# Row-maximum pass of the attention scores on VectorE: where the fused add-and-max writes its elementwise result

A Trainium2 kernel in raw Bass, reviewed for correctness before it was run.

## The reference

~~~python
import numpy as np
import jax
import jax.numpy as jnp
def _softmax(x, axis=-1):
    return jax.nn.softmax(x, axis=axis)
def _gelu(x):
    return jax.nn.gelu(x, approximate=True)
def _silu(x):
    return jax.nn.silu(x)
def _sigmoid(x):
    return jax.nn.sigmoid(x)
def _layernorm(x, axis=-1, eps=1e-05):
    m = jnp.mean(x, axis=axis, keepdims=True)
    v = jnp.var(x, axis=axis, keepdims=True)
    return (x - m) / jnp.sqrt(v + eps)
def _scatter_add(tgt, idx, src, axis=0):
    return tgt.at[idx].add(src)
def _segment_sum(src, seg, n):
    return jax.ops.segment_sum(src, seg, n)
kernel_name = 'mk_sandwich_d1_jaxref_r8_9dc564'
def setup_inputs(seed: int=0):
    np.random.seed(seed)
    _w = jnp.asarray
    def _L0_attn_setup():
        import jax, jax.numpy as jnp
        import numpy as np
        D_MODEL = 128
        NHEAD = 16
        D_K = D_MODEL // NHEAD
        MAX_REL = 128
        key = jax.random.key(seed)
        ks = jax.random.split(key, 6)
        B, S = (4, 256)
        s = 1.0 / np.sqrt(D_MODEL)
        x = jax.random.normal(ks[0], (B, S, D_MODEL), dtype=jnp.float32)
        W_qkv = jax.random.normal(ks[1], (D_MODEL, 3 * D_MODEL), dtype=jnp.float32) * s
        b_qkv = jnp.zeros((3 * D_MODEL,), dtype=jnp.float32)
        W_out = jax.random.normal(ks[2], (D_MODEL, D_MODEL), dtype=jnp.float32) * s
        b_out = jnp.zeros((D_MODEL,), dtype=jnp.float32)
        rel_bias = jax.random.normal(ks[3], (2 * MAX_REL + 1, NHEAD), dtype=jnp.float32) * 0.02
        return {'x': x, 'W_qkv': W_qkv, 'b_qkv': b_qkv, 'W_out': W_out, 'b_out': b_out, 'rel_bias': rel_bias}
    _L0_attn_in = _L0_attn_setup()
    def _L0_ffn_setup():
        import jax, jax.numpy as jnp
        import numpy as np
        D_IN, D_HID = (128, 512)
        def _ternary(key, shape):
            return jax.random.randint(key, shape, -1, 2).astype(jnp.float32)
        def _tlin(x, w, s):
            return jnp.einsum('bsi,oi->bso', x, w) * s
        key = jax.random.key(seed)
        ks = jax.random.split(key, 12)
        inv = lambda fan: 1.0 / np.sqrt(fan).astype(np.float32)
        return {'x': jax.random.normal(ks[0], (4, 256, D_IN), dtype=jnp.float32), 'w1_w': _ternary(ks[1], (D_HID, D_IN)), 'w1_s': jax.random.uniform(ks[2], (D_HID,), dtype=jnp.float32) * inv(D_IN), 'w2_w': _ternary(ks[3], (D_HID, D_IN)), 'w2_s': jax.random.uniform(ks[4], (D_HID,), dtype=jnp.float32) * inv(D_IN), 'h1_w': _ternary(ks[5], (D_HID, D_HID)), 'h1_s': jax.random.uniform(ks[6], (D_HID,), dtype=jnp.float32) * inv(D_HID), 'h2_w': _ternary(ks[7], (D_HID, D_HID)), 'h2_s': jax.random.uniform(ks[8], (D_HID,), dtype=jnp.float32) * inv(D_HID), 'w3_w': _ternary(ks[9], (D_IN, D_HID)), 'w3_s': jax.random.uniform(ks[10], (D_IN,), dtype=jnp.float32) * inv(D_HID)}
    _L0_ffn_in = _L0_ffn_setup()
    _d = {'L0_attn_x': _L0_attn_in['x'], 'L0_attn_W_qkv': _L0_attn_in['W_qkv'], 'L0_attn_b_qkv': _L0_attn_in['b_qkv'], 'L0_attn_W_out': _L0_attn_in['W_out'], 'L0_attn_b_out': _L0_attn_in['b_out'], 'L0_attn_rel_bias': _L0_attn_in['rel_bias'], 'L0_ffn_w1_w': _L0_ffn_in['w1_w'], 'L0_ffn_w1_s': _L0_ffn_in['w1_s'], 'L0_ffn_w2_w': _L0_ffn_in['w2_w'], 'L0_ffn_w2_s': _L0_ffn_in['w2_s'], 'L0_ffn_h1_w': _L0_ffn_in['h1_w'], 'L0_ffn_h1_s': _L0_ffn_in['h1_s'], 'L0_ffn_h2_w': _L0_ffn_in['h2_w'], 'L0_ffn_h2_s': _L0_ffn_in['h2_s'], 'L0_ffn_w3_w': _L0_ffn_in['w3_w'], 'L0_ffn_w3_s': _L0_ffn_in['w3_s']}
    _x0 = _d['L0_attn_x']
    _d['L0_attn_x'] = jax.random.normal(jax.random.fold_in(jax.random.key(seed), 1), (8, 256, 128), dtype=_x0.dtype)
    del _x0
    return _d
def reference(L0_attn_x, L0_attn_W_qkv, L0_attn_b_qkv, L0_attn_W_out, L0_attn_b_out, L0_attn_rel_bias, L0_ffn_w1_w, L0_ffn_w1_s, L0_ffn_w2_w, L0_ffn_w2_s, L0_ffn_h1_w, L0_ffn_h1_s, L0_ffn_h2_w, L0_ffn_h2_s, L0_ffn_w3_w, L0_ffn_w3_s):
    def _L0_attn_ref(x, W_qkv, b_qkv, W_out, b_out, rel_bias):
        import jax, jax.numpy as jnp
        import numpy as np
        D_MODEL = 128
        NHEAD = 16
        D_K = D_MODEL // NHEAD
        MAX_REL = 128
        B, S, D = x.shape
        qkv = x @ W_qkv + b_qkv
        qkv = qkv.reshape(B, S, 3, NHEAD, D_K)
        q, k, v = (qkv[:, :, 0], qkv[:, :, 1], qkv[:, :, 2])
        scores = jnp.einsum('bihd,bjhd->bhij', q, k) / jnp.sqrt(jnp.float32(D_K))
        idxs = jnp.arange(S)
        rel = jnp.clip(idxs[:, None] - idxs[None, :] + MAX_REL, 0, 2 * MAX_REL)
        bias = rel_bias[rel]
        scores = scores + jnp.transpose(bias, (2, 0, 1))[None]
        attn = jax.nn.softmax(scores, axis=-1)
        out = jnp.einsum('bhij,bjhd->bihd', attn, v).reshape(B, S, D)
        return out @ W_out + b_out
    def _L0_ffn_ref(x, w1_w, w1_s, w2_w, w2_s, h1_w, h1_s, h2_w, h2_s, w3_w, w3_s):
        import jax, jax.numpy as jnp
        import numpy as np
        D_IN, D_HID = (128, 512)
        def _ternary(key, shape):
            return jax.random.randint(key, shape, -1, 2).astype(jnp.float32)
        def _tlin(x, w, s):
            return jnp.einsum('bsi,oi->bso', x, w) * s
        h = jax.nn.silu(_tlin(x, w1_w, w1_s)) * _tlin(x, w2_w, w2_s)
        h = jax.nn.gelu(_tlin(h, h1_w, h1_s), approximate=False)
        h = jax.nn.gelu(_tlin(h, h2_w, h2_s), approximate=False)
        return _tlin(h, w3_w, w3_s)
    x = L0_attn_x
    x = x + _layernorm(_L0_attn_ref(_layernorm(x, axis=-1), L0_attn_W_qkv, L0_attn_b_qkv, L0_attn_W_out, L0_attn_b_out, L0_attn_rel_bias), axis=-1)
    x = x + _layernorm(_L0_ffn_ref(_layernorm(x, axis=-1), L0_ffn_w1_w, L0_ffn_w1_s, L0_ffn_w2_w, L0_ffn_w2_s, L0_ffn_h1_w, L0_ffn_h1_s, L0_ffn_h2_w, L0_ffn_h2_s, L0_ffn_w3_w, L0_ffn_w3_s), axis=-1)
    return x
_drawn_inputs = setup_inputs
def setup_inputs(seed=0):
    import zlib
    import numpy as np
    out = dict(_drawn_inputs(seed))
    spreads = {'L0_attn_b_qkv': (0.0, 0.1), 'L0_attn_b_out': (0.0, 0.1)}
    factors = {'L0_attn_rel_bias': 7.081}
    for name, (base, spread) in spreads.items():
        noise = np.random.default_rng([zlib.crc32(name.encode()), seed]).standard_normal(out[name].shape)
        drawn = base * np.exp(spread * noise) if base else spread * noise
        out[name] = jnp.asarray(drawn.astype(out[name].dtype))
    for name, factor in factors.items():
        out[name] = (out[name] * factor).astype(out[name].dtype)
    return out
~~~

## The kernel before

This version failed with a data race:

~~~text
RaceCondition: Single-core race (core 0)
WRITE(scratch) without proper synchronization with prior op WRITE(scratch) which is DVE instruction #80, but this WRITE is only synchronized with DVE instructions through #78.
Prior Instruction I-528 : DVE TENSOR_TENSOR_REDUCE_ADD_MAX out=[dt.float32@scratch_set:[[256, 128], [1, 256]], dt.float32@mx_set:[[32, 128], [1, 1]]] in=[dt.float32@ms0_set:[[512, 128], [1, 256]], dt.float32@big_set+255:[[8192, 128], [-1, 256]], -340000000000000000000000000000000000000, 1] isa_opcode=174 verify=True op_name=TENSOR_TENSOR_REDUCE_ADD_MAX rd1_en=True subdim=0 shape=CustomDveShape.TTSS imm2=0.0 row=1 perf_max=0 stateful=False 
Current Instruction I-529 : DVE TENSOR_TENSOR_REDUCE_ADD_MAX out=[dt.float32@scratch_set:[[256, 128], [1, 256]], dt.float32@mx_set+1:[[32, 128], [1, 1]]] in=[dt.float32@ms0_set+256:[[512, 128], [1, 256]], dt.float32@big_set+639:[[8192, 128], [-1, 256]], -340000000000000000000000000000000000000, 1] isa_opcode=174 verify=True op_name=TENSOR_TENSOR_REDUCE_ADD_MAX rd1_en=True subdim=0 shape=CustomDveShape.TTSS imm2=0.0 row=1 perf_max=0 stateful=False 
~~~

~~~python
import concourse.bass as bass
from concourse import mybir
from contextlib import ExitStack
F32 = mybir.dt.float32
F32R = mybir.dt.float32r
ALU = mybir.AluOpType
ACT = mybir.ActivationFunctionType
B, S, D = 8, 256, 128
H, DK = 16, 8
HID = 512
P = 128
EPS = 1e-5
TOK = B * S
NT = TOK // P
TPB = S // P
MAX_REL = 128
REL = 2 * MAX_REL + 1
WIN = P + S
EXT = WIN + P - 1
CH = 512
NCH = TOK // CH
TPC = CH // P
NK = HID // P
PAIRS = H // 2
GROUPS = H // 4
HALF = H // 2
PARTS = 4
KROWS = PARTS * DK
VC = DK + 1
PRING = 4
def windows(ap, start, step, count, width):
    return bass.AP(tensor=ap.tensor, offset=ap.offset + start, ap=[list(ap.ap[0]), [step, count], [1, width]])
def reverse(ap):
    n = ap.shape[-1]
    return bass.AP(tensor=ap.tensor, offset=ap.offset + n - 1, ap=[list(ap.ap[0]), [-1, n]])
def reverse_rows(ap):
    (row, m), (_, n) = ap.ap[1], ap.ap[2]
    return bass.AP(tensor=ap.tensor, offset=ap.offset + n - 1, ap=[list(ap.ap[0]), [row, m], [-1, n]])
def build(nc, x, wq, wk, wv, bq, bk, bv, wo, bo, ext, ext_max, w1, s1, w2, s2, h1, h1s, h2, h2s, w3, w3s,
          ident_in, out):
    ctx = ExitStack()
    with ctx:
        def sb(name, shape, dt=F32):
            return ctx.enter_context(nc.sbuf_tensor(name, shape, dt))
        def sem(name):
            return ctx.enter_context(nc.semaphore(name))
        ident = sb("ident", [P, P])
        identr = sb("identr", [P, P], F32R)
        wq_sb = sb("wq_sb", [P, D])
        wk_sb = sb("wk_sb", [P, D])
        wv_sb = sb("wv_sb", [P, D])
        wo_sb = sb("wo_sb", [P, D])
        bq_sb = sb("bq_sb", [P, 2])
        bv_bc = sb("bv_bc", [P, D])
        bo_bc = sb("bo_bc", [P, D])
        w3s_bc = sb("w3s_bc", [P, D])
        xs = sb("xs", [P, NT, D])
        stats = sb("stats", [P, TPC, 6])
        mv = sb("mv", [P, TPC, 2])
        rstd = sb("rstd", [P, TPC])
        mhalf = sb("mhalf", [P, TPC])
        xn = sb("xn", [P, TPC, D])
        xT = sb("xT", [P, CH])
        qk_hi = sb("qk_hi", [P, 2, CH], F32R)
        qk_lo = sb("qk_lo", [P, 2, CH], F32R)
        q_rows = sb("q_rows", [P, 2, HALF, S], F32R)
        k_rows = sb("k_rows", [P, 2, HALF, S], F32R)
        vx = sb("vx", [P, NT, H, VC])
        v_near = sb("v_near", [P, 2, TPB, H, VC])
        big = sb("big", [P, NK * TOK])
        bias_max = big[:, 0:H * WIN].rearrange("p (h c) -> p h c", h=H)
        bias_hi = sb("bias_hi", [P, H, WIN], F32R)
        bias_lo = sb("bias_lo", [P, H, WIN], F32R)
        scratch = sb("scratch", [P, S])
        pad = sb("pad", [P, 1])
        mx = sb("mx", [P, TPB, H])
        mrow = sb("mrow", [HALF, 2, S], F32R)
        ring = sb("ring", [P, PRING * 4 * S])
        probs = ring[:, :].rearrange("p (a k j n) -> p a k j n", a=PRING, k=2, j=2)
        bias_raw = ring[:, 0:2 * 4 * WIN].rearrange("p (a h c) -> p a h c", a=2, h=4)
        oT = big[:, H * WIN:H * WIN + 2 * GROUPS * S].rearrange(
            "p (a g n) -> p a g n", a=2, g=GROUPS)
        qk_f = big[:, H * WIN:H * WIN + 2 * CH].rearrange("p (a n) -> p a n", a=2)
        rsum = sb("rsum", [P, H])
        on = sb("on", [P, TPB, D])
        onT = sb("onT", [P, S])
        y = sb("y", [P, TPB, D])
        z = sb("z", [P, TPB, D])
        zT = sb("zT", [P, TOK])
        w1_sb = sb("w1_sb", [P, HID])
        w2_sb = sb("w2_sb", [P, HID])
        h1_sb = sb("h1_sb", [P, NK, HID])
        h2_sb = sb("h2_sb", [P, NK, HID])
        w3_sb = sb("w3_sb", [P, NK, D])
        hs = sb("hs", [P, 4, NK])
        g0 = big[:, :].rearrange("p (k n) -> p k n", k=NK)
        a1 = ring[:, 0:NK * CH].rearrange("p (k n) -> p k n", k=NK)
        a2 = ring[:, NK * CH:2 * NK * CH].rearrange("p (k n) -> p k n", k=NK)
        gate = sb("gate", [P, 2, CH])
        st = [ctx.enter_context(nc.psum_tensor(f"st{i}", [P, 2, 2 * S], F32)) for i in range(2)]
        ms = [ctx.enter_context(nc.psum_tensor(f"ms{i}", [P, 2, S], F32)) for i in range(2)]
        pv = ctx.enter_context(nc.psum_tensor("pv", [P, 512], F32))
        misc = ctx.enter_context(nc.psum_tensor("misc", [P, 512], F32))
        bank = [st[0][:, 0, :], st[0][:, 1, :], st[1][:, 0, :], st[1][:, 1, :],
                ms[0][:, :, :].rearrange("p a n -> p (a n)"), ms[1][:, :, :].rearrange("p a n -> p (a n)"),
                pv[:, :], misc[:, :]]
        HBANK = ((0, 1, 2, 3), (4, 5, 6, 3))
        q_dram = nc.dram_tensor("q_parts", (2, P, TOK), F32, kind="Internal").ap()
        k_dram = nc.dram_tensor("k_parts", (2, P, TOK), F32, kind="Internal").ap()
        x_in = sem("x_in")
        qkv_w_in = sem("qkv_w_in")
        max_bias_in = sem("max_bias_in")
        raw_in = [sem(f"raw_in{i}") for i in range(2)]
        ffn_w_in = sem("ffn_w_in")
        const_set = sem("const_set")
        psum_zeroed = sem("psum_zeroed")
        identr_set = sem("identr_set")
        bias_hi_set = sem("bias_hi_set")
        bias_lo_set = sem("bias_lo_set")
        dve_order = sem("dve_order")
        var_set = sem("var_set")
        rstd_set = sem("rstd_set")
        xn_set = sem("xn_set")
        xnT_ready = sem("xnT_ready")
        xT_set = sem("xT_set")
        q_ready = sem("q_ready")
        k_ready = sem("k_ready")
        v_ready = sem("v_ready")
        qk_f_set = sem("qk_f_set")
        qk_hi_set = sem("qk_hi_set")
        qk_lo_set = sem("qk_lo_set")
        v_set = sem("v_set")
        parts_out = sem("parts_out")
        rows_in = [sem(f"rows_in{i}") for i in range(2)]
        mrow_in = [sem(f"mrow_in{i}") for i in range(2)]
        ms_ready = sem("ms_ready")
        ms_read = sem("ms_read")
        mT_ready = sem("mT_ready")
        mrow_set = sem("mrow_set")
        st_ready = sem("st_ready")
        exp_done = sem("exp_done")
        pv_ready = sem("pv_ready")
        oT_set = sem("oT_set")
        o_ready = sem("o_ready")
        on_set = sem("on_set")
        onT_ready = sem("onT_ready")
        onT_set = sem("onT_set")
        y_ready = sem("y_ready")
        y_read = sem("y_read")
        y_norm = sem("y_norm")
        x1_set = sem("x1_set")
        v_near_set = sem("v_near_set")
        z_set = sem("z_set")
        zT_ready = sem("zT_ready")
        zT_set = sem("zT_set")
        up_ready = sem("up_ready")
        silu_done = sem("silu_done")
        g0_set = sem("g0_set")
        a1_ready = sem("a1_ready")
        a1_set = sem("a1_set")
        a2_ready = sem("a2_ready")
        a2_set = sem("a2_set")
        y3_ready = sem("y3_ready")
        y3_read = sem("y3_read")
        y3_norm = sem("y3_norm")
        out_set = sem("out_set")
        out_done = sem("out_done")
        block = ctx.enter_context(nc.Block())
        ROW_DMAS = 2 * PARTS
        PARTS_OUT = 4 * 16
        def loop_batches(eng, batch):
            batch(0, 0)
            with eng.Fori(0, (B - 2) // 2) as i:
                batch(i * 2 + 1, 1)
                batch(i * 2 + 2, 0)
            batch(B - 1, 1)
        @block.sync
        def _(sp):
            xv = x.rearrange("(t p) d -> p t d", p=P)
            for c in range(NCH):
                sp.dma_start(xs[:, c * TPC:(c + 1) * TPC, :], xv[:, c * TPC:(c + 1) * TPC, :]).then_inc(x_in, 16)
                if c == 0:
                    for dst, src in ((ident, ident_in), (wq_sb, wq), (wk_sb, wk), (wv_sb, wv), (bq_sb[:, 0:1], bq),
                                     (bq_sb[:, 1:2], bk), (bv_bc, bv.broadcast_to((P, D))),
                                     (wo_sb, wo), (bo_bc, bo.broadcast_to((P, D))),
                                     (w3s_bc, w3s.broadcast_to((P, D)))):
                        sp.dma_start(dst[:, :], src).then_inc(qkv_w_in, 16)
            sp.dma_start(bias_max[:, :, :], bass.AP(tensor=ext_max.tensor, offset=0,
                                                    ap=[[1, P], [EXT, H], [1, WIN]])).then_inc(max_bias_in, 16)
            for g in range(4):
                if g >= 2:
                    sp.wait_ge(bias_hi_set, g - 1)
                    sp.wait_ge(bias_lo_set, g - 1)
                sp.dma_start(bias_raw[:, g % 2, :, :],
                             bass.AP(tensor=ext.tensor, offset=4 * g * EXT,
                                     ap=[[1, P], [EXT, 4], [1, WIN]])).then_inc(raw_in[g % 2], 16)
                if g == 1:
                    with sp.Fori(0, NCH) as c:
                        tok = bass.ds(c * CH, CH)
                        sp.wait_ge(qk_hi_set, c * 2 + 2)
                        sp.dma_start(q_dram[0, :, tok], qk_hi[:, 0, :].bitcast(F32)).then_inc(parts_out, 16)
                        sp.dma_start(k_dram[0, :, tok], qk_hi[:, 1, :].bitcast(F32)).then_inc(parts_out, 16)
                        sp.wait_ge(qk_lo_set, c * 2 + 2)
                        sp.dma_start(q_dram[1, :, tok], qk_lo[:, 0, :].bitcast(F32)).then_inc(parts_out, 16)
                        sp.dma_start(k_dram[1, :, tok], qk_lo[:, 1, :].bitcast(F32)).then_inc(parts_out, 16)
                    sp.wait_ge(parts_out, NCH * PARTS_OUT)
                    sp.wait_ge(const_set, 4)
            def load_rows(b, par, half):
                for c in range(PARTS):
                    r = 2 * 32 * half + DK * c
                    for rows, dram, part in ((q_rows, q_dram, c // 2), (k_rows, k_dram, c % 2)):
                        src = dram[part, 64 * half:64 * (half + 1), bass.ds(b * S, S)]
                        sp.dma_start(rows[r:r + DK, par, :, :].bitcast(F32),
                                     src.rearrange("(t d) n -> d t n", d=DK)).then_inc(rows_in[half], 16)
            def load_mrow(b, par, half):
                sp.wait_ge(mrow_set, b * 2 + 1 + half)
                r = 64 * half + KROWS
                sp.dma_start(q_rows[r:r + 1, par, :, :].bitcast(F32), mrow[:, half, :].bitcast(F32)).then_inc(mrow_in[half], 16)
            for b in range(2):
                for half in range(2):
                    load_rows(b, b, half)
            load_mrow(0, 0, 0)
            def batch(b, par, more=True, ahead=True):
                load_mrow(b, par, 1)
                if ahead:
                    sp.wait_ge(st_ready, b * PAIRS + PAIRS // 2)
                    load_rows(b + 2, par, 0)
                if more:
                    load_mrow(b + 1, 1 - par, 0)
                if ahead:
                    sp.wait_ge(st_ready, b * PAIRS + PAIRS)
                    load_rows(b + 2, par, 1)
            with sp.Fori(0, (B - 2) // 2) as i:
                batch(i * 2, 0)
                batch(i * 2 + 1, 1)
            batch(B - 2, 0, ahead=False)
            batch(B - 1, 1, more=False, ahead=False)
            ov = out.rearrange("(t p) d -> p t d", p=P)
            for dst, src in ((w1_sb[:, :], w1), (w2_sb[:, :], w2), (h1_sb[:, :, :], h1), (h2_sb[:, :, :], h2),
                             (w3_sb[:, :, :], w3), (hs[:, 0, :], s1), (hs[:, 1, :], s2), (hs[:, 2, :], h1s),
                             (hs[:, 3, :], h2s)):
                sp.dma_start(dst, src).then_inc(ffn_w_in, 16)
            with sp.Fori(0, NCH) as c:
                sp.wait_ge(out_set, c + 1)
                sp.dma_start(ov[:, bass.ds(c * TPC, TPC), :], xs[:, bass.ds(c * TPC, TPC), :]).then_inc(out_done, 16)
            sp.wait_ge(out_done, NCH * 16)
        @block.gpsimd
        def _(pool):
            nc.gpsimd.memset(mhalf[:, :], -0.5).then_inc(const_set, 1)
            pool.wait_ge(const_set, 1)
            nc.gpsimd.memset(vx[:, :, :, DK:VC], 1.0).then_inc(const_set, 1)
            for n, r in ((2, KROWS), (3, 64 + KROWS)):
                pool.wait_ge(const_set, n)
                nc.gpsimd.memset(k_rows[r:r + 1, :, :, :].bitcast(F32), 1.0).then_inc(const_set, 1)
            def inv_std(n, width):
                pool.wait_ge(var_set, n)
                nc.gpsimd.tensor_tensor(rstd[:, 0:width], mv[:, 0:width, 1], mhalf[:, 0:width],
                                        ALU.pow).then_inc(rstd_set, 1)
            pool.wait_ge(const_set, 4)
            with pool.Fori(0, NCH) as c:
                inv_std(c + 1, TPC)
            for g in range(4):
                pool.wait_ge(bias_hi_set, g + 1)
                nc.gpsimd.tensor_tensor(bias_lo[:, 4 * g:4 * g + 4, :], reverse_rows(bias_raw[:, g % 2, :, :]),
                                        bias_hi[:, 4 * g:4 * g + 4, :].bitcast(F32),
                                        ALU.subtract).then_inc(bias_lo_set, 1)
            pool.wait_ge(v_set, NCH)
            def keep_near(b, par):
                nc.gpsimd.tensor_copy(v_near[:, par, :, :, :],
                                      vx[:, bass.ds(b * TPB, TPB), :, :]).then_inc(v_near_set, 1)
            keep_near(0, 0)
            keep_near(1, 1)
            def batch(b, par):
                pool.wait_ge(pv_ready, b * GROUPS + GROUPS)
                keep_near(b + 2, par)
                inv_std(b * 2 + NCH + 1, TPB)
                inv_std(b * 2 + NCH + 2, TPB)
            with pool.Fori(0, (B - 2) // 2) as i:
                batch(i * 2, 0)
                batch(i * 2 + 1, 1)
            for b in (B - 2, B - 1):
                inv_std(b * 2 + NCH + 1, TPB)
                inv_std(b * 2 + NCH + 2, TPB)
            with pool.Fori(0, NCH) as c:
                inv_std(c + NCH + 2 * B + 1, TPC)
        @block.vector
        def _(dve):
            nc.vector.memset(pv[:, :], 0.0).then_inc(psum_zeroed, 1)
            dve.wait_ge(qkv_w_in, 160)
            nc.vector.tensor_copy(identr[:, :], ident[:, :]).then_inc(identr_set, 1)
            def hold(semaphore, value):
                dve.wait_ge(semaphore, value)
                nc.vector.memset(pad[0:1, :], 0.0)
            def moments(src, tiles, base):
                for t in range(tiles):
                    last = nc.vector.bn_stats(stats[:, t, :], src(t))
                last.then_inc(dve_order, 1)
                hold(dve_order, base + 1)
                for t in range(tiles):
                    last = nc.vector.bn_aggr(mv[:, t, :], stats[:, t, :])
                last.then_inc(dve_order, 1)
                dve.wait_ge(dve_order, base + 2)
                nc.vector.tensor_scalar(mv[:, 0:tiles, 1], mv[:, 0:tiles, 1], EPS, None, ALU.add).then_inc(var_set, 1)
            def normalize(dst, src, t):
                return nc.vector.tensor_scalar(dst, src, mv[:, t, 0:1], rstd[:, t:t + 1], ALU.subtract, ALU.mult)
            scale = float(1.0 / DK ** 0.5)
            dve.wait_ge(x_in, NCH * 16)
            dve.wait_ge(const_set, 4)
            def chunk(c, first=False):
                tile = lambda t: xs[:, bass.ds(c * TPC + t, 1), :].rearrange("p o d -> p (o d)")
                moments(tile, TPC, c * 2)
                dve.wait_ge(rstd_set, c + 1)
                if not first:
                    dve.wait_ge(xnT_ready, c)
                for t in range(TPC):
                    last = normalize(xn[:, t, :], tile(t), t)
                last.then_inc(xn_set, 1)
                if not first:
                    dve.wait_ge(qk_hi_set, c * 2)
                for i, ready in ((0, q_ready), (1, k_ready)):
                    dve.wait_ge(ready, c + 1)
                    nc.vector.tensor_scalar(qk_f[:, i, :], bank[1 + i], bq_sb[:, i:i + 1], scale if i == 0 else 1.0,
                                            ALU.add, ALU.mult).then_inc(qk_f_set, 1)
                dve.wait_ge(v_ready, c + 1)
                nc.vector.tensor_tensor(
                    vx[:, bass.ds(c * TPC, TPC), :, 0:DK],
                    bank[3].rearrange("p (t h d) -> p t h d", t=TPC, h=H),
                    bv_bc[:, :].rearrange("p (o h d) -> p o h d", o=1, h=H).broadcast_to((P, TPC, H, DK)),
                    ALU.add).then_inc(v_set, 1)
                if not first:
                    dve.wait_ge(parts_out, c * PARTS_OUT)
                for i in range(2):
                    dve.wait_ge(qk_hi_set, c * 2 + (i + 1))
                    nc.vector.tensor_tensor(qk_lo[:, i, :], qk_f[:, i, :], qk_hi[:, i, :].bitcast(F32),
                                            ALU.subtract).then_inc(qk_lo_set, 1)
            chunk(0, first=True)
            with dve.Fori(1, NCH) as c:
                chunk(c)
            dve.wait_ge(max_bias_in, 16)
            def maxima(b, s):
                for it in range(TPB):
                    hold(ms_ready, b * (2 * PAIRS) + (2 * s + it + 1))
                    for k in range(2):
                        h = 2 * s + k
                        col = P - it * P
                        last = nc.vector.tensor_tensor_reduce(
                            out=scratch[:, :], in0=ms[it][:, k, :], in1=reverse(bias_max[:, h, WIN - S - col:WIN - col]), scale=1.0,
                            scalar=-3.4e38, op0=ALU.add, op1=ALU.max, accum_out=mx[:, it, h:h + 1])
                    last.then_inc(ms_read, 1)
            base = 2 * NCH
            def weigh(b, it):
                dve.wait_ge(o_ready, b * TPB + it + 1)
                heads = misc[:, :].rearrange("p (h c) -> p h c", h=H)
                n = b * 6 + base + 1 + it
                nc.vector.reciprocal(rsum[:, :], heads[:, :, DK]).then_inc(dve_order, 1)
                dve.wait_ge(dve_order, n)
                nc.vector.tensor_tensor(
                    on[:, it, :].rearrange("p (h d) -> p h d", h=H), heads[:, :, 0:DK],
                    rsum[:, :].rearrange("p (h o) -> p h o", o=1).broadcast_to((P, H, DK)),
                    ALU.mult).then_inc(on_set, 1)
            def attn_moments(b):
                dve.wait_ge(y_ready, b + 1)
                nc.vector.tensor_tensor(y[:, :, :], misc[:, 0:TPB * D].rearrange("p (t d) -> p t d", t=TPB),
                                        bo_bc[:, :].rearrange("p (o d) -> p o d", o=1).broadcast_to((P, TPB, D)),
                                        ALU.add).then_inc(y_read, 1)
                hold(y_read, b + 1)
                moments(lambda t: y[:, t, :], TPB, b * 6 + base + 2)
            def residual(b, tile):
                dve.wait_ge(rstd_set, b * 2 + NCH + 1)
                for t in range(TPB):
                    last = normalize(y[:, t, :], y[:, t, :], t)
                last.then_inc(y_norm, 1)
                dve.wait_ge(y_norm, b + 1)
                xb = xs[:, bass.ds(b * TPB, TPB), :] if not isinstance(b, int) else xs[:, TPB * b:TPB * b + TPB, :]
                nc.vector.tensor_tensor(xb, xb, y[:, :, :], ALU.add).then_inc(x1_set, 1)
                hold(x1_set, b + 1)
                moments(lambda t: xs[:, bass.ds(b * TPB + t, 1), :].rearrange("p o d -> p (o d)"), TPB,
                        b * 6 + base + 4)
            def second_norm(b):
                dve.wait_ge(rstd_set, b * 2 + NCH + 2)
                if not (isinstance(b, int) and b == 0):
                    dve.wait_ge(zT_ready, b)
                for t in range(TPB):
                    last = normalize(z[:, t, :], xs[:, bass.ds(b * TPB + t, 1), :].rearrange("p o d -> p (o d)"), t)
                last.then_inc(z_set, 1)
            for s in range(PAIRS):
                maxima(0, s)
            def batch(b, par, post=True, more=True):
                for s in range(PAIRS):
                    if post:
                        if s in (2, 3):
                            weigh(b - 1, s - 2)
                        if s == 5:
                            attn_moments(b - 1)
                        if s == 6:
                            residual(b - 1, None)
                        if s == 7:
                            second_norm(b - 1)
                    if more:
                        maxima(b + 1, s)
            batch(0, 0, post=False)
            with dve.Fori(0, (B - 2) // 2) as i:
                batch(i * 2 + 1, 1)
                batch(i * 2 + 2, 0)
            batch(B - 1, 1, more=False)
            weigh(B - 1, 0)
            weigh(B - 1, 1)
            attn_moments(B - 1)
            residual(B - 1, None)
            second_norm(B - 1)
            dve.wait_ge(ffn_w_in, 144)
            with dve.Fori(0, NCH) as c:
                for k in range(NK):
                    dve.wait_ge(silu_done, c * NK + (k + 1))
                    nc.vector.scalar_tensor_tensor(
                        out=g0[:, k, bass.ds(c * CH, CH)], in0=bank[2 * k + 1], scalar=hs[:, 1, k:k + 1],
                        in1=gate[:, k % 2, :], op0=ALU.mult, op1=ALU.mult).then_inc(g0_set, 1)
            base3 = base + 6 * B
            with dve.Fori(0, NCH) as c:
                dve.wait_ge(y3_ready, c + 1)
                yv = xn[:, :, :]
                nc.vector.tensor_tensor(yv, bank[7].rearrange("p (t d) -> p t d", t=TPC),
                                        w3s_bc[:, :].rearrange("p (o d) -> p o d", o=1).broadcast_to((P, TPC, D)),
                                        ALU.mult).then_inc(y3_read, 1)
                hold(y3_read, c + 1)
                moments(lambda t: xn[:, t, :], TPC, c * 2 + base3)
                dve.wait_ge(rstd_set, c + (NCH + 2 * B + 1))
                for t in range(TPC):
                    last = normalize(xn[:, t, :], xn[:, t, :], t)
                last.then_inc(y3_norm, 1)
                dve.wait_ge(y3_norm, c + 1)
                xc = xs[:, bass.ds(c * TPC, TPC), :]
                nc.vector.tensor_tensor(xc, xc, yv, ALU.add).then_inc(out_set, 1)
        @block.scalar
        def _(act):
            def chunk(c, first=False):
                act.wait_ge(xnT_ready, c + 1)
                if not first:
                    act.wait_ge(v_ready, c)
                nc.scalar.copy(xT[:, :], bank[0]).then_inc(xT_set, 1)
                if not first:
                    act.wait_ge(parts_out, c * PARTS_OUT)
                for i in range(2):
                    act.wait_ge(qk_f_set, c * 2 + (i + 1))
                    nc.scalar.copy(qk_hi[:, i, :], qk_f[:, i, :]).then_inc(qk_hi_set, 1)
            chunk(0, first=True)
            with act.Fori(1, NCH) as c:
                chunk(c)
            for g in range(4):
                act.wait_ge(raw_in[g % 2], 16 * (g // 2 + 1))
                nc.scalar.copy(bias_hi[:, 4 * g:4 * g + 4, :], reverse_rows(bias_raw[:, g % 2, :, :])).then_inc(bias_hi_set, 1)
            def minus_max(b, half):
                act.wait_ge(mT_ready, b * 2 + 1 + half)
                if not (isinstance(b, int) and b == 0):
                    act.wait_ge(mrow_in[half], b * 16)
                nc.scalar.mul(mrow[:, half, :], misc[0:HALF, 0:S], -1.0).then_inc(mrow_set, 1)
            def probabilities(b, s, first=False):
                act.wait_ge(st_ready, b * PAIRS + (s + 1))
                if not (first and s < PRING):
                    act.wait_ge(pv_ready, b * GROUPS + ((s - PRING) // 2 + 1))
                nc.scalar.activation(probs[:, s % PRING, :, :, :].rearrange("p k j n -> p (k j n)"),
                                     st[s % 2][:, :, :].rearrange("p k n -> p (k n)"), ACT.Exp).then_inc(exp_done, 1)
            def keep_weighted(b, par, g):
                act.wait_ge(pv_ready, b * GROUPS + (g + 1))
                nc.scalar.copy(oT[:, par, g, :], pv[:, 0:S]).then_inc(oT_set, 1)
            def keep_onT(b):
                act.wait_ge(onT_ready, b + 1)
                nc.scalar.copy(onT[:, :], misc[:, 0:S]).then_inc(onT_set, 1)
            def keep_zT(b):
                act.wait_ge(zT_ready, b + 1)
                nc.scalar.copy(zT[:, bass.ds(b * S, S)], misc[:, 0:S]).then_inc(zT_set, 1)
            minus_max(0, 0)
            def batch(b, par, first=False, more=True):
                for s in range(PAIRS):
                    if s == 1:
                        minus_max(b, 1)
                    if s == 4 and not first:
                        keep_onT(b - 1)
                    if s == 6 and more:
                        minus_max(b + 1, 0)
                    probabilities(b, s, first)
                    if s == 0 and not first:
                        keep_weighted(b - 1, 1 - par, GROUPS - 1)
                    if s >= 2 and s % 2 == 0:
                        keep_weighted(b, par, s // 2 - 1)
                if not first:
                    keep_zT(b - 1)
            batch(0, 0, first=True)
            with act.Fori(0, (B - 2) // 2) as i:
                batch(i * 2 + 1, 1)
                batch(i * 2 + 2, 0)
            batch(B - 1, 1, more=False)
            keep_weighted(B - 1, 1, GROUPS - 1)
            keep_onT(B - 1)
            keep_zT(B - 1)
            act.wait_ge(ffn_w_in, 144)
            def gates(c, first=False):
                for k in range(NK):
                    act.wait_ge(up_ready, c * NK + (k + 1))
                    if not (first and k < 2):
                        act.wait_ge(g0_set, c * NK + (k - 1))
                    nc.scalar.activation(gate[:, k % 2, :], bank[2 * k], ACT.Silu,
                                         scale=hs[:, 0, k:k + 1]).then_inc(silu_done, 1)
            gates(0, first=True)
            with act.Fori(1, NCH) as c:
                gates(c)
            with act.Fori(0, NCH) as c:
                for i, (ready, dst, done) in enumerate(((a1_ready, a1, a1_set), (a2_ready, a2, a2_set))):
                    for k in range(NK):
                        act.wait_ge(ready, c * NK + (k + 1))
                        nc.scalar.activation(dst[:, k, :], bank[HBANK[i][k]], ACT.Gelu,
                                             scale=hs[:, 2 + i, k:k + 1]).then_inc(done, 1)
        @block.tensor
        def _(pe):
            mm = nc.tensor.matmul
            pe.wait_ge(qkv_w_in, 160)
            def chunk(c, first=False):
                pe.wait_ge(xn_set, c + 1)
                if not first:
                    pe.wait_ge(xT_set, c)
                for t in range(TPC):
                    last = nc.tensor.transpose(bank[0][:, t * P:(t + 1) * P], xn[:, t, :], ident[:, :])
                last.then_inc(xnT_ready, 1)
                pe.wait_ge(xT_set, c + 1)
                if not first:
                    pe.wait_ge(qk_f_set, c * 2)
                mm(bank[1], wq_sb[:, :], xT[:, :], start=True, stop=True).then_inc(q_ready, 1)
                mm(bank[2], wk_sb[:, :], xT[:, :], start=True, stop=True).then_inc(k_ready, 1)
                if not first:
                    pe.wait_ge(v_set, c)
                for t in range(TPC):
                    last = mm(bank[3][:, t * P:(t + 1) * P], xT[:, t * P:(t + 1) * P], wv_sb[:, :],
                              start=True, stop=True)
                last.then_inc(v_ready, 1)
            chunk(0, first=True)
            with pe.Fori(1, NCH) as c:
                chunk(c)
            def rows(r, par, h, extra):
                r0 = 64 * (h // HALF)
                return r[r0:r0 + KROWS + extra, par, h % HALF, :]
            def max_scores(b, par, s, first=False):
                if s % (PAIRS // 2) == 0:
                    pe.wait_ge(rows_in[s // (PAIRS // 2)], b * (ROW_DMAS * 16) + ROW_DMAS * 16)
                for it in range(TPB):
                    if not (first and s == 0):
                        pe.wait_ge(ms_read, b * (2 * PAIRS) + (2 * s + it - 1))
                    for k in range(2):
                        h = 2 * s + k
                        last = mm(ms[it][:, k, :], rows(q_rows, par, h, 0)[:, it * P:(it + 1) * P],
                                  rows(k_rows, par, h, 0), start=True, stop=True)
                    last.then_inc(ms_ready, 1)
            def maxima_T(b, half):
                pe.wait_ge(ms_read, b * (2 * PAIRS) + PAIRS * (half + 1))
                for it in range(TPB):
                    last = mm(misc[0:HALF, it * P:(it + 1) * P], mx[:, it, half * HALF:(half + 1) * HALF],
                              ident[:, :], start=True, stop=True)
                last.then_inc(mT_ready, 1)
            def scores(b, par, s, first=False):
                if s % (PAIRS // 2) == 0:
                    pe.wait_ge(mrow_in[s // (PAIRS // 2)], b * 16 + 16)
                if not (first and s < 2):
                    pe.wait_ge(exp_done, b * PAIRS + (s - 1))
                for k in range(2):
                    h = 2 * s + k
                    o = st[s % 2][:, k, :]
                    mm(o, identr[:, :], windows(bias_hi[:, h, :], 0, P, 2, S), start=True, stop=False)
                    mm(o, identr[:, :], windows(bias_lo[:, h, :], 0, P, 2, S), start=False, stop=False)
                    for j, jt in enumerate((1, 0)):
                        last = mm(o[:, j * S:(j + 1) * S], rows(k_rows, par, h, 1)[:, jt * P:(jt + 1) * P],
                                  rows(q_rows, par, h, 1), start=False, stop=(j == 1))
                last.then_inc(st_ready, 1)
            def weighted(b, par, g, first=False):
                pe.wait_ge(exp_done, b * PAIRS + (2 * g + 2))
                if g == 0:
                    pe.wait_ge(v_near_set, b + 1)
                if not (first and g == 0):
                    pe.wait_ge(oT_set, b * GROUPS + g)
                for j, jt in enumerate((1, 0)):
                    for r in range(4):
                        h = 4 * g + r
                        last = mm(pv[32 * r:32 * r + VC, 0:S], v_near[:, par, jt, h, :],
                                  probs[:, (2 * g + r // 2) % PRING, r % 2, j, :], start=(j == 0), stop=(j == 1))
                last.then_inc(pv_ready, 1)
            def back(b, par, it):
                if it == 0:
                    pe.wait_ge(oT_set, b * GROUPS + GROUPS)
                else:
                    pe.wait_ge(on_set, b * TPB + it)
                for g in range(GROUPS):
                    last = nc.tensor.transpose(misc[:, g * P:(g + 1) * P], oT[:, par, g, it * P:(it + 1) * P],
                                               ident[:, :])
                last.then_inc(o_ready, 1)
            def heads_T(b):
                pe.wait_ge(on_set, b * TPB + TPB)
                for it in range(TPB):
                    last = nc.tensor.transpose(misc[:, it * P:(it + 1) * P], on[:, it, :], ident[:, :])
                last.then_inc(onT_ready, 1)
            def project(b):
                pe.wait_ge(onT_set, b + 1)
                for it in range(TPB):
                    last = mm(misc[:, it * P:(it + 1) * P], onT[:, it * P:(it + 1) * P], wo_sb[:, :],
                              start=True, stop=True)
                last.then_inc(y_ready, 1)
            def norm_T(b):
                pe.wait_ge(z_set, b + 1)
                for it in range(TPB):
                    last = nc.tensor.transpose(misc[:, it * P:(it + 1) * P], z[:, it, :], ident[:, :])
                last.then_inc(zT_ready, 1)
            pe.wait_ge(qk_f_set, 2 * NCH)
            pe.wait_ge(v_set, NCH)
            for s in range(PAIRS):
                max_scores(0, 0, s, first=True)
            maxima_T(0, 0)
            pe.wait_ge(identr_set, 1)
            pe.wait_ge(bias_hi_set, 4)
            pe.wait_ge(bias_lo_set, 4)
            pe.wait_ge(psum_zeroed, 1)
            def batch(b, par, first=False, more=True):
                for s in range(PAIRS):
                    if more:
                        max_scores(b + 1, 1 - par, s)
                    if s == 1:
                        if first:
                            pe.wait_ge(mrow_set, 1)
                        else:
                            pe.wait_ge(oT_set, b * GROUPS)
                        maxima_T(b, 1)
                    scores(b, par, s, first)
                    if s == 0 and not first:
                        weighted(b - 1, 1 - par, GROUPS - 1)
                    if s >= 2 and s % 2 == 0:
                        weighted(b, par, s // 2 - 1, first)
                    if s == 1 and not first:
                        pe.wait_ge(mrow_set, b * 2 + 2)
                        back(b - 1, 1 - par, 0)
                    if s == 2 and not first:
                        back(b - 1, 1 - par, 1)
                    if s == 3 and not first:
                        heads_T(b - 1)
                    if s == 4 and not first:
                        project(b - 1)
                    if s == 5 and more:
                        if first:
                            pe.wait_ge(mrow_set, 2)
                        else:
                            pe.wait_ge(y_read, b)
                        maxima_T(b + 1, 0)
                    if s == 7 and not first:
                        if more:
                            pe.wait_ge(mrow_set, b * 2 + 3)
                        else:
                            pe.wait_ge(y_read, b)
                        norm_T(b - 1)
            batch(0, 0, first=True)
            with pe.Fori(0, (B - 2) // 2) as i:
                batch(i * 2 + 1, 1)
                batch(i * 2 + 2, 0)
            batch(B - 1, 1, more=False)
            weighted(B - 1, 1, GROUPS - 1)
            pe.wait_ge(zT_set, B - 1)
            back(B - 1, 1, 0)
            back(B - 1, 1, 1)
            heads_T(B - 1)
            project(B - 1)
            pe.wait_ge(y_read, B)
            norm_T(B - 1)
            pe.wait_ge(ffn_w_in, 144)
            pe.wait_ge(exp_done, B * PAIRS)
            pe.wait_ge(ms_read, B * 2 * PAIRS)
            pe.wait_ge(oT_set, B * GROUPS)
            pe.wait_ge(zT_set, B)
            def gates(c, first=False):
                for k in range(NK):
                    if not first:
                        pe.wait_ge(g0_set, c * NK + (k - NK + 1))
                    zc = zT[:, bass.ds(c * CH, CH)]
                    mm(bank[2 * k], w1_sb[:, k * P:(k + 1) * P], zc, start=True, stop=True)
                    mm(bank[2 * k + 1], w2_sb[:, k * P:(k + 1) * P], zc, start=True, stop=True).then_inc(up_ready, 1)
            gates(0, first=True)
            with pe.Fori(1, NCH) as c:
                gates(c)
            pe.wait_ge(g0_set, NCH * NK)
            def layer1(c, first=False):
                for k in range(NK):
                    if not first:
                        if k < 3:
                            pe.wait_ge(a1_set, c * NK + (k - NK + 1))
                        else:
                            pe.wait_ge(a2_set, c * NK)
                    for j in range(NK):
                        last = mm(bank[HBANK[0][k]], h1_sb[:, j, k * P:(k + 1) * P], g0[:, j, bass.ds(c * CH, CH)],
                                  start=(j == 0), stop=(j == NK - 1))
                    last.then_inc(a1_ready, 1)
            def layer2(c, first=False):
                pe.wait_ge(a1_set, c * NK + NK)
                for k in range(NK):
                    if not first and k < 3:
                        pe.wait_ge(a2_set, c * NK + (k - NK + 1))
                    for j in range(NK):
                        last = mm(bank[HBANK[1][k]], h2_sb[:, j, k * P:(k + 1) * P], a1[:, j, :],
                                  start=(j == 0), stop=(j == NK - 1))
                    last.then_inc(a2_ready, 1)
            def layer3(c, first=False):
                pe.wait_ge(a2_set, c * NK + NK)
                if not first:
                    pe.wait_ge(y3_read, c)
                for t in range(TPC):
                    for j in range(NK):
                        last = mm(bank[7][:, t * P:(t + 1) * P], a2[:, j, t * P:(t + 1) * P], w3_sb[:, j, :],
                                  start=(j == 0), stop=(j == NK - 1))
                last.then_inc(y3_ready, 1)
            layer1(0, first=True)
            layer2(0, first=True)
            layer1(1)
            layer3(0, first=True)
            layer2(1)
            with pe.Fori(2, NCH) as c:
                layer1(c)
                layer3(c - 1)
                layer2(c)
            layer3(NCH - 1)
    return nc
def kernel(**inputs):
    import numpy as np
    import concourse.bacc as bacc
    from concourse.bass_utils import run_bass_kernel_spmd
    a = {k.removeprefix("L0_"): np.asarray(v) for k, v in inputs.items()}
    w = a["attn_W_qkv"]
    bqkv = a["attn_b_qkv"]
    rel = np.ascontiguousarray(a["attn_rel_bias"].T)
    pad = ((0, 0), (P - 1, EXT - REL - (P - 1)))
    col = lambda v: v.reshape(-1, 1)
    tiles = lambda v: v.reshape(NK, P).T
    weights = lambda m, n: m.T.reshape(NK, P, n).transpose(1, 0, 2)
    arrays = {
        "x": a["attn_x"].reshape(TOK, D),
        "wq": w[:, 0:D], "wk": w[:, D:2 * D], "wv": w[:, 2 * D:3 * D],
        "bq": col(bqkv[0:D]), "bk": col(bqkv[D:2 * D]), "bv": bqkv[None, 2 * D:3 * D],
        "wo": a["attn_W_out"], "bo": a["attn_b_out"][None, :],
        "ext": np.pad(rel, pad, mode="edge")[:, ::-1], "ext_max": np.pad(rel[:, ::-1], pad, mode="edge")[:, ::-1],
        "w1": a["ffn_w1_w"].T, "s1": tiles(a["ffn_w1_s"]), "w2": a["ffn_w2_w"].T, "s2": tiles(a["ffn_w2_s"]),
        "h1": weights(a["ffn_h1_w"], HID), "h1s": tiles(a["ffn_h1_s"]),
        "h2": weights(a["ffn_h2_w"], HID), "h2s": tiles(a["ffn_h2_s"]),
        "w3": weights(a["ffn_w3_w"], D), "w3s": a["ffn_w3_s"][None, :],
        "ident_in": np.eye(P, dtype=np.float32),
    }
    arrays = {k: np.ascontiguousarray(v) for k, v in arrays.items()}
    nc = bacc.Bacc("TRN2", target_bir_lowering=False, num_devices=1)
    args = [nc.dram_tensor(k, v.shape, mybir.dt.from_np(v.dtype), kind="ExternalInput").ap() for k, v in arrays.items()]
    out = nc.dram_tensor("out", (TOK, D), F32, kind="ExternalOutput").ap()
    build(nc, *args, out)
    r = run_bass_kernel_spmd(nc, [arrays], core_ids=[0])
    return r.results[0]["out"].reshape(B, S, D)
~~~

## The change

The softmax needs a per-row maximum of score plus relative bias, which VectorE takes with one fused `tensor_tensor_reduce` per head and query tile. Only the `accum_out` column in `mx` is wanted; the elementwise sum is a by-product. The change drops the shared SBUF tile that received the by-product and writes it back over the score block in PSUM. Each head then has its own destination, and the existing `ms_ready`/`ms_read` handshake with TensorE already protects it.

~~~diff
--- before.py
+++ after.py
@@ -70,9 +70,8 @@
         big = sb("big", [P, NK * TOK])
         bias_max = big[:, 0:H * WIN].rearrange("p (h c) -> p h c", h=H)
         bias_hi = sb("bias_hi", [P, H, WIN], F32R)
         bias_lo = sb("bias_lo", [P, H, WIN], F32R)
-        scratch = sb("scratch", [P, S])
         pad = sb("pad", [P, 1])
         mx = sb("mx", [P, TPB, H])
         mrow = sb("mrow", [HALF, 2, S], F32R)
         ring = sb("ring", [P, PRING * 4 * S])
@@ -343,9 +342,9 @@
                     for k in range(2):
                         h = 2 * s + k
                         col = P - it * P
                         last = nc.vector.tensor_tensor_reduce(
-                            out=scratch[:, :], in0=ms[it][:, k, :], in1=reverse(bias_max[:, h, WIN - S - col:WIN - col]), scale=1.0,
+                            out=ms[it][:, k, :], in0=ms[it][:, k, :], in1=reverse(bias_max[:, h, WIN - S - col:WIN - col]), scale=1.0,
                             scalar=-3.4e38, op0=ALU.add, op1=ALU.max, accum_out=mx[:, it, h:h + 1])
                     last.then_inc(ms_read, 1)
             base = 2 * NCH
             def weigh(b, it):
~~~

## The check

The check is the build for the chip, then a run in the instruction-level simulator with its race detector on. The run must end, and the outputs must be finite and agree with the reference within bounds. The ways it can end:

A. it passes
B. a data race: two accesses to the same memory (SBUF, PSUM or DRAM) that nothing orders, a PSUM bank conflict among them
C. a semaphore race: a wait that different increments can meet, or an increment or clear that is not ordered with a wait and can change what the wait sees
D. deadlock or hang: instructions wait on each other for ever, whether the build finds the cycle, the simulator stops, or the run times out
E. NaN or inf turns up in an output or on the way
F. wrong values: finite, but they differ from the reference by more than the check allows
G. a read of memory that was never written or still holds another tile's data, or an access out of bounds
H. the build refuses the kernel: no space, an operand or instruction that the hardware rules do not allow, or a check of the builder such as low-precision accumulation
I. the chip stops the program with an error

## The review, before the run

**In-place PSUM output.** `ms[it]` is `[P, 2, S]` fp32, 2 KiB, one bank per `it`. TensorE fills both halves and increments `ms_ready`; VectorE rewrites both halves, and the k=1 instruction increments `ms_read`. TensorE refills that bank only after `pe.wait_ge(ms_read, b * (2 * PAIRS) + (2 * s + it - 1))`. For s=1, it=0 that is 1, the count after the first pair, so it covers both k writes. The two k outputs are disjoint columns. Safe.

**Operand rules.** The output is fp32, so it meets the 4-byte PSUM write rule. Only `in0` comes from PSUM; `in1` is SBUF. `out` and `in0` have the same forward pattern, so each element is read before it is overwritten. Nobody reads the block afterwards, and the next matmul has `start=True`. Safe.

**Later users of these banks.** The FFN reuses banks 4 and 5 only after `pe.wait_ge(ms_read, B * 2 * PAIRS)`, which is 128 = 8 batches × 16 increments. Safe.

**`mx`.** Each instruction writes its own column. `maxima_T` waits for 8 or 16 increments of the batch. Rewriting a half for the next batch comes after TensorE has transposed it. Safe.

**Same-engine write order.** The earlier report shows that the detector wants a semaphore even between two VectorE writes in program order. The Trainium skill's page "VectorE: DVE Perf Modes" likewise says that the drain between instructions is not a visibility fence.

The numbers in the report can be rebuilt. Two setup instructions plus four chunks of 19 (4 `bn_stats`, 1 pad memset, 4 `bn_aggr`, 1 add, 4 normalizes, 2 `qk_f`, 1 `vx`, 2 `qk_lo`) make 78. The pad memset of the first `hold` in `maxima` is #79, and the two reductions are #80 and #81. "Synchronized through #78" is exactly the last `qk_lo`, known through `qk_lo_set`, the row DMAs, TensorE and `ms_ready`. No credit for program order is visible.

**`pad`, the least trusted place.** `hold(ms_ready, ...)` runs once per `it`, and each call does `nc.vector.memset(pad[0:1, :], 0.0)` on the same element.
- At s=0, it=0 the write is #79. At s=0, it=1 it is #82, after `ms_ready >= 2`.
- TensorE's second `max_scores` group has no `ms_read` wait when `first and s == 0`, so that wait still carries VectorE only through #78. Writes #79 and #82 of `pad` are unordered.
- In steady state it does not heal. The s=1, it=0 wait carries `ms_read >= 1`, which is #81, while the last pad write is #82. The handshake always lags two steps and the pad write only one.

The other holds wait on semaphores that VectorE itself incremented (`dve_order`, `y_read`, `x1_set`, `y3_read`), so their pad writes are ordered. The earlier run stopped at #81, before #82, so it gives no evidence that this pair is tolerated. The change removes the `scratch` pair and leaves this one, three instructions after #79.

**A second doubtful place.** In the last FFN loop, `xn` is read by the final add and rewritten in the next trip after `y3_ready`. That wait carries only `y3_read`, not `out_set`. This is an unordered same-engine write after read, if the detector counts those.

**Deadlock and counts.** The diff alters no increment or wait. Per batch there are 16 `ms_ready` and 16 `ms_read`. `dve_order` takes 6 per batch on a base of 8, as `base = 2 * NCH` expects.

**Numerics.** Scores, bias window and reduction are unchanged. The maximum only shifts the exponent.

The main way to be wrong is a detector that excuses a repeated one-element memset on one engine.

A 0.22, B 0.70, C 0.01, D 0.01, E 0.01, F 0.02, G 0.01, H 0.02, I 0.00

Forecast: B.

## The result

The version failed with a semaphore race.

~~~text
SemaphoreRace: SP (I-118) increments semaphore 125:rows_in0 from 128 to 144 and is not ordered after PE (I-1622)'s wait for it >= 128, which can be met by SP (I-102) (incremented it to 16), SP (I-103) (incremented it to 32), SP (I-104) (incremented it to 48), SP (I-105) (incremented it to 64), SP (I-106) (incremented it to 80), SP (I-107) (incremented it to 96), SP (I-108) (incremented it to 112), SP (I-109) (incremented it to 128) and also by SP (I-103) (incremented it to 32), SP (I-104) (incremented it to 48), SP (I-105) (incremented it to 64), SP (I-106) (incremented it to 80), SP (I-107) (incremented it to 96), SP (I-108) (incremented it to 112), SP (I-109) (incremented it to 128) and this update: on hardware the wait may pass after either.
~~~

## The repair

A later version passed the same check. Against the failing version:

~~~diff
--- before.py
+++ after.py
@@ -27,6 +27,7 @@
 PARTS = 4
 KROWS = PARTS * DK
 VC = DK + 1
+PADS = 128
 PRING = 4
 def windows(ap, start, step, count, width):
     return bass.AP(tensor=ap.tensor, offset=ap.offset + start, ap=[list(ap.ap[0]), [step, count], [1, width]])
@@ -71,7 +72,7 @@
         bias_max = big[:, 0:H * WIN].rearrange("p (h c) -> p h c", h=H)
         bias_hi = sb("bias_hi", [P, H, WIN], F32R)
         bias_lo = sb("bias_lo", [P, H, WIN], F32R)
-        pad = sb("pad", [P, 1])
+        pad = sb("pad", [P, PADS])
         mx = sb("mx", [P, TPB, H])
         mrow = sb("mrow", [HALF, 2, S], F32R)
         ring = sb("ring", [P, PRING * 4 * S])
@@ -130,7 +131,7 @@
         qk_lo_set = sem("qk_lo_set")
         v_set = sem("v_set")
         parts_out = sem("parts_out")
-        rows_in = [sem(f"rows_in{i}") for i in range(2)]
+        rows_in = [[sem(f"rows_in{i}{p}") for p in range(2)] for i in range(2)]
         mrow_in = [sem(f"mrow_in{i}") for i in range(2)]
         ms_ready = sem("ms_ready")
         ms_read = sem("ms_read")
@@ -210,7 +211,7 @@
                     for rows, dram, part in ((q_rows, q_dram, c // 2), (k_rows, k_dram, c % 2)):
                         src = dram[part, 64 * half:64 * (half + 1), bass.ds(b * S, S)]
                         sp.dma_start(rows[r:r + DK, par, :, :].bitcast(F32),
-                                     src.rearrange("(t d) n -> d t n", d=DK)).then_inc(rows_in[half], 16)
+                                     src.rearrange("(t d) n -> d t n", d=DK)).then_inc(rows_in[half][par], 16)
             def load_mrow(b, par, half):
                 sp.wait_ge(mrow_set, b * 2 + 1 + half)
                 r = 64 * half + KROWS
@@ -287,9 +288,12 @@
             nc.vector.memset(pv[:, :], 0.0).then_inc(psum_zeroed, 1)
             dve.wait_ge(qkv_w_in, 160)
             nc.vector.tensor_copy(identr[:, :], ident[:, :]).then_inc(identr_set, 1)
+            held = [0]
             def hold(semaphore, value):
                 dve.wait_ge(semaphore, value)
-                nc.vector.memset(pad[0:1, :], 0.0)
+                if not isinstance(value, int):
+                    held[0] += 1
+                    nc.vector.memset(pad[0:1, held[0] % PADS:held[0] % PADS + 1], 0.0)
             def moments(src, tiles, base):
                 for t in range(tiles):
                     last = nc.vector.bn_stats(stats[:, t, :], src(t))
@@ -415,10 +419,11 @@
                         out=g0[:, k, bass.ds(c * CH, CH)], in0=bank[2 * k + 1], scalar=hs[:, 1, k:k + 1],
                         in1=gate[:, k % 2, :], op0=ALU.mult, op1=ALU.mult).then_inc(g0_set, 1)
             base3 = base + 6 * B
-            with dve.Fori(0, NCH) as c:
+            def last_norm(c, first=False):
+                if not first:
+                    dve.wait_ge(out_set, c)
                 dve.wait_ge(y3_ready, c + 1)
-                yv = xn[:, :, :]
-                nc.vector.tensor_tensor(yv, bank[7].rearrange("p (t d) -> p t d", t=TPC),
+                nc.vector.tensor_tensor(xn[:, :, :], bank[7].rearrange("p (t d) -> p t d", t=TPC),
                                         w3s_bc[:, :].rearrange("p (o d) -> p o d", o=1).broadcast_to((P, TPC, D)),
                                         ALU.mult).then_inc(y3_read, 1)
                 hold(y3_read, c + 1)
@@ -429,7 +434,10 @@
                 last.then_inc(y3_norm, 1)
                 dve.wait_ge(y3_norm, c + 1)
                 xc = xs[:, bass.ds(c * TPC, TPC), :]
-                nc.vector.tensor_tensor(xc, xc, yv, ALU.add).then_inc(out_set, 1)
+                nc.vector.tensor_tensor(xc, xc, xn[:, :, :], ALU.add).then_inc(out_set, 1)
+            last_norm(0, first=True)
+            with dve.Fori(1, NCH) as c:
+                last_norm(c)
         @block.scalar
         def _(act):
             def chunk(c, first=False):
@@ -539,7 +547,7 @@
                 return r[r0:r0 + KROWS + extra, par, h % HALF, :]
             def max_scores(b, par, s, first=False):
                 if s % (PAIRS // 2) == 0:
-                    pe.wait_ge(rows_in[s // (PAIRS // 2)], b * (ROW_DMAS * 16) + ROW_DMAS * 16)
+                    pe.wait_ge(rows_in[s // (PAIRS // 2)][par], b * (ROW_DMAS * 8) + ROW_DMAS * (16 - 8 * par))
                 for it in range(TPB):
                     if not (first and s == 0):
                         pe.wait_ge(ms_read, b * (2 * PAIRS) + (2 * s + it - 1))
~~~

## Which parts matter

Each of these was run through the same check:

- only the part of the repair at lines 30 to 30 (from `PRING = 4`) of the failing version: failed with a semaphore race, as before
- the repair without its part at lines 74 to 74 (from `pad = sb("pad", [P, 1])`) of the failing version: was refused by the build ("IndexError: slice (Some(1), Some(2), None) for dimension 1 is out of range [0, 1] for [128, 1] /   line 341, in _: chunk(c) /   line 314, in chunk: moments(tile, TPC, c * 2)")
- the repair without its part at lines 290 to 292 (from `def hold(semaphore, value):`) of the failing version: failed with a data race ("RaceCondition: Single-core race (core 0) / WRITE(pad) without proper synchronization with prior op WRITE(pad) which is DVE instruction #79, but this WRITE is only synchronized with DVE instructions through #78. / Prior Instruction I-527 : DVE Memset wait:S[ms_ready]>=1 out=[dt.float32@pad_set:[[128, 1], [1, 128]]] mode=Const constant=0 ")

## Why

**The fault.** Before its main loop, SP loads the rows of two batches:

`for b in range(2): for half in range(2): load_rows(b, b, half)`

Each `load_rows` issues `ROW_DMAS = 2 * PARTS` = 8 DMAs. Each ends in `.then_inc(rows_in[half], 16)`, so one call adds 128. Both batches use the same semaphore for a given half, and SP waits for nothing between the calls.

The instruction numbers fit that order:
- I-102 to I-109 are batch 0, half 0, and take `rows_in0` from 0 to 128.
- I-110 to I-117 are batch 0, half 1, on the other semaphore.
- I-118 is the first DMA of batch 1, half 0, and takes `rows_in0` from 128 to 144.

On PE, `max_scores` waits for `b * (ROW_DMAS * 16) + ROW_DMAS * 16`, which is `b * 128 + 128`. For half 0 the value 128 occurs only at b=0, so I-1622 is the wait of `max_scores(0, 0, 0, first=True)`. It is meant to say that all eight batch 0 loads have landed.

Nothing makes I-118 come after that wait. The sum 128 can therefore be seven loads of batch 0 plus I-118. The tool prints exactly this second set: I-103 to I-109 and "this update", without I-102. PE would then read `q_rows` and `k_rows` with one load missing.

`rows_in[1]` has the same shape in the prologue. The run stopped before it could report that one.

The loop does not share the fault. Inside `batch`, `load_rows(b + 2, par, 0)` follows `st_ready >= b * PAIRS + PAIRS // 2`. PE raises that count only after its half 0 wait for batch b+1. Half 1 is ordered the same way by `b * PAIRS + PAIRS`.

The diff under review did not create this. The same lines stand in the version before it, which stopped earlier on `scratch`.

**What removes it.** The repair makes `rows_in` a pair per half, one semaphore per parity, and increments `rows_in[half][par]`. The wait becomes `b * (ROW_DMAS * 8) + ROW_DMAS * (16 - 8 * par)`, which is 128, 128, 256, 256 for b = 0 to 3. Batch 0 and batch 1 no longer add to one count. The next increment of either semaphore is batch b+2, already behind `st_ready`. By the code this is a cure, not a silencing.

No run isolates these lines. The nearest is the repair without its `hold` part: it keeps the split, and its first failure is no longer the semaphore race but a race on `pad`.

**The other lines.**
- `PADS = 128` alone changed nothing.
- The wider `pad` is needed by the new `hold`; without it the build gives the IndexError.
- The new `hold` removes a second, separate fault. Without it the run fails on `WRITE(pad)`, #79, synchronized through #78. It skips the memset when the value is a Python int and gives each remaining call in the code its own column, which the trips of a loop reuse. Nothing reads `pad`.
- `last_norm` with `dve.wait_ge(out_set, c)` orders the last read of `xn` before its rewrite. No run shows whether the check needs it.

**Not settled.** Why the semaphore race came before the `pad` race may be a matter of timing: I-118's increment seems to fall after #81 and before the second `pad` write is reported. No run prints those times.

## On a chip

Yes, it could do harm: the Trainium skill's DMA page says that two DMAs in flight on one semaphore can satisfy a wait before the first has landed, and reports stale partitions seen on trn2. By that page's rule these loads, with an outermost dimension of 8 on both sides, would use 8 engines, so SP would post 8 of each 16 at issue and PE could read missing `q_rows` or `k_rows` data. No chip run of this kernel is shown.

## The review in hindsight

The review forecast B and gave C 0.01. The step that went wrong is "Deadlock and counts. The diff alters no increment or wait." That was true, but it took unchanged semaphores for safe ones and checked only totals for `ms_ready`, `ms_read` and `dve_order`. `rows_in` is not mentioned.

The review had the right principle in hand. It wrote that the earlier run stopped at #81 "so it gives no evidence that this pair is tolerated", and applied this to `pad` alone. The same holds for every semaphore whose later increments had not yet been seen.

The code showed it. Two `load_rows` calls for the same half stand in the prologue with no wait between them, both on `rows_in[half]`, and PE waits for the intermediate value 128. `raw_in`, which also has two loads in flight, is already split in two by `g % 2`.

The `pad` finding was sound: the run without the new `hold` fails there with #79 and #78, as worked out. It was a real second fault, but not the first to be reported.

## What to carry to other kernels

When several DMAs in flight add to one semaphore, list every increment that can arrive before a wait for an intermediate value runs; if one that the wait does not mean to count can arrive while a counted one is still in flight, the wait does not tell which data landed. Prologues that preload two buffers deserve this check, even where the steady loop is ordered; one semaphore per buffer in flight keeps the two counts apart, and the next load on each semaphore must still be checked to come after the wait on the current one. After a fix for an early failure, check the unchanged code too, because the earlier run says nothing about what lay beyond its stop.
